# A change to a kernel

A Trainium2 kernel in raw Bass. Each change is traced through the code before it is run; then its result is given, and at the end why.

## The inputs

From the reference program:

~~~python
kernel_name = 'mk_macaron_d2_jaxref_r8_13ceb9'
~~~

The reference program's inputs, by name, type and shape:

~~~text
L0_attn_x: float32 [8, 256, 128]
L0_attn_w_qkv: float32 [384, 128]
L0_attn_b_qkv: float32 [384]
L0_attn_w_lepe: float32 [128, 1, 3]
L0_attn_b_lepe: float32 [128]
L0_ffn_router_w: float32 [64, 128]
L0_ffn_w_gate: float32 [64, 128, 96]
L0_ffn_w_up: float32 [64, 128, 96]
L0_ffn_w_down: float32 [64, 96, 128]
L0_ffn_ws_gate_up: float32 [128, 192]
L0_ffn_ws_down: float32 [96, 128]
L1_attn_Wq: float32 [128, 1024]
L1_attn_bq: float32 [1024]
L1_attn_Wk: float32 [128, 1024]
L1_attn_Wv: float32 [128, 1024]
L1_attn_Wproj: float32 [1024, 128]
L1_attn_bproj: float32 [128]
L1_attn_Wr: float32 [128, 160]
L1_attn_br: float32 [160]
L1_attn_b_nd: float32 [10, 128]
L1_ffn_Wg: float32 [128, 8]
L1_ffn_bg: float32 [8]
L1_ffn_W1: float32 [8, 128, 512]
L1_ffn_b1: float32 [8, 512]
L1_ffn_W2: float32 [8, 512, 128]
L1_ffn_b2: float32 [8, 128]
~~~

## The kernel

This version passes the check below. Parts that the changes do not touch are left out, as marked.

~~~python
from contextlib import ExitStack
import numpy as np
import concourse.bass as bass
from concourse import mybir
F32 = mybir.dt.float32
BF16 = mybir.dt.bfloat16
I32 = mybir.dt.int32
F32R = mybir.dt.float32r
ALU = mybir.AluOpType
ACT = mybir.ActivationFunctionType
AX = mybir.AxisListType
ds = bass.ds
P = 128
BATCH = 8
SEQ = 256
TOKENS = BATCH * SEQ
TILES = TOKENS // P
BLOCK = 512
EPS = 1e-5
E0, TOP0, F0, CAPACITY = 64, 8, 96, 64
# ... lines 21 to 23 left out
    def __init__(self, sem, start=0):
        self.sem, self.n = sem, start
    def on(self, ins):
        self.n += 1
        ins.then_inc(self.sem, 1)
        return self.n
class Core:
# ... lines 31 to 40 stand in the diff
    nc, ctx = core.nc, core.ctx
    core.x = ctx.enter_context(nc.sbuf_tensor("x", [P, TILES, P], F32))
    core.ident = ctx.enter_context(nc.sbuf_tensor("ident", [P, P], F32))
    core.identb = ctx.enter_context(nc.sbuf_tensor("identb", [P, P], BF16))
    core.tri = ctx.enter_context(nc.sbuf_tensor("tri", [P, P], BF16))
    core.ones = ctx.enter_context(nc.sbuf_tensor("ones", [P, P], BF16))
    core.psum = ctx.enter_context(nc.psum_tensor("psum", [P, 8, 512], F32))
    core.bank = [core.psum[:, i, :] for i in range(8)]
    core.const_filled = core.sem("const_filled")
    core.const_ready = core.sem("const_ready")
    def pool(eng):
        eng.memset(core.ident[:, :], 0.0).then_inc(core.const_filled, 1)
        eng.memset(core.identb[:, :], 0.0).then_inc(core.const_filled, 1)
        eng.memset(core.tri[:, :], 1.0).then_inc(core.const_filled, 1)
        eng.memset(core.ones[:, :], 1.0).then_inc(core.const_ready, 1)
        eng.wait_ge(core.const_filled, 3)
        for m in (core.ident, core.identb):
            eng.affine_select(out=m[:, :], in_=m[:, :], compare_op=ALU.not_equal, fill=1.0,
                              base=0, pattern=[[-1, P]], channel_multiplier=1).then_inc(core.const_ready, 1)
        eng.affine_select(out=core.tri[:, :], in_=core.tri[:, :], compare_op=ALU.is_ge, fill=0.0,
                          base=0, pattern=[[1, P]], channel_multiplier=-1).then_inc(core.const_ready, 1)
    return pool
class LayerNorm:
    def __init__(self, core, ctx, name):
        nc = core.nc
        self.core = core
        sb = lambda n, s, d=F32: ctx.enter_context(nc.sbuf_tensor(f"{name}_{n}", s, d))
        self.xn = sb("xn", [P, TILES, P])
        self.xnT = sb("xnT", [P, TOKENS])
# ... lines 70 to 79 left out
        self.xn_ready = core.sem(f"{name}_xn_ready")
        self.turned = core.sem(f"{name}_turned")
        self.xnT_ready = core.sem(f"{name}_xnT_ready")
    def vector(self, dve):
        c = Chain(self.chain)
        def step(ins):
            dve.wait_ge(c.sem, c.on(ins))
# ... lines 87 to 94 left out
        dve.tensor_scalar(ve, self.mean_var[:, :, 1], EPS, None, ALU.add).then_inc(self.var_ready, 1)
# ... lines 96 to 101 left out
        for t in range(TILES):
            dve.tensor_scalar(self.xn[:, t, :], x[:, t, :], self.mean_var[:, t, 0:1], self.rstd[:, t:t + 1],
                              ALU.subtract, ALU.mult).then_inc(self.xn_ready, 1)
    def tensor(self, pe):
        for t in range(TILES):
            pe.wait_ge(self.xn_ready, t + 1)
# ... lines 108 to 111 left out
    def scalar(self, act):
        act.wait_ge(self.var_ready, 1)
        act.activation(self.std[:, :], self.ve[:, :], ACT.Sqrt).then_inc(self.std_ready, 1)
        for q in range(4):
            act.wait_ge(self.turned, q + 1)
            act.activation(self.xnT[:, 512 * q:512 * q + 512], self.ps[q][:, :], ACT.Copy).then_inc(self.xnT_ready, 1)
# ... lines 118 to 126 left out
def mixture_one(core, name, ctx, w):
    nc = core.nc
    sb = lambda n, s, d=F32: ctx.enter_context(nc.sbuf_tensor(f"{name}_{n}", s, d))
    ln = LayerNorm(core, ctx, name)
    bank = core.bank
    NB = TOKENS // BLOCK
    SLOTS = 2
# ... lines 134 to 152 left out
    weight = sb("weight", [P, TILES, E1])
    wrest = sb("wrest", [P, TILES, E1])
    wpart = sb("wpart", [P, TILES, W3], BF16)
# ... lines 156 to 167 left out
    sem = lambda n: core.sem(f"{name}_{n}")
    loaded = sem("loaded")
# ... lines 170 to 196 left out
    def sync(sp):
        sp.dma_start(wg[:, :], w["Wg"]).then_inc(loaded, 16)
        sp.dma_start(bg[:, :], w["bg"].unsqueeze(0).to_broadcast([P, E1])).then_inc(loaded, 16)
        sp.dma_start(b1[:, :, :], w["b1"]).then_inc(loaded, 16)
        for i in range(3):
            sp.dma_start(b2[E1 * i:E1 * i + E1, :], w["b2"]).then_inc(loaded, 16)
# ... lines 203 to 208 left out
    def gpsimd(pool):
# ... lines 210 to 214 left out
        pool.affine_select(out=lower[:, :, :], in_=lower[:, :, :], compare_op=ALU.is_gt, fill=0.0,
                           base=0, pattern=[[1, E1], [-1, E1]], channel_multiplier=0).then_inc(consts, 1)
        for i in range(3):
            pool.wait_ge(filled, 2 + i)
            pool.affine_select(out=select[:, :, :], in_=select[:, :, :], compare_op=ALU.not_equal, fill=1.0,
                               base=-E1 * i, pattern=[[-1, E1], [0, P]], channel_multiplier=1).then_inc(filled, 1)
        for e in range(E1):
            pool.wait_ge(w_high, e + 1)
            for full, high, low in ((w1, w1h, w1l), (w2, w2h, w2l)):
                rest_part(pool, low[:, e, :], full[:, e % RAW, :], high[:, e, :]).then_inc(w_rest, 1)
        def rest(b, e):
# ... lines 226 to 236 left out
    def tensor(pe):
        ln.tensor(pe)
        pe.wait_ge(loaded, 6 * 16)
        for q in range(4):
            pe.wait_ge(ln.xnT_ready, q + 1)
# ... lines 242 to 253 left out
        def spread(b, e):
            pe.wait_ge(h_weighted, b * (E1 * FC1) + (e * FC1 + FC1))
            pe.matmul(ps_w[e % 2], select[:, e, :], wT[:, ds(b * BLOCK, BLOCK)], start=True, stop=True).then_inc(w_spread, 1)
# ... lines 257 to 270 left out
        def turn(b):
            pe.wait_ge(y_copied, b + 2)
            pe.wait_ge(y_added, b + 1)
            for t in range(4):
                last = pe.transpose(ps_t[:, P * t:P * t + P], yT[:, P * t:P * t + P], core.ident[:, :])
            last.then_inc(y_turned, 1)
        pe.sem_inc(relu_done, 4)
        pe.sem_inc(down_done, SLOTS)
        pe.sem_inc(h_weighted, 2 * FC1)
        pe.sem_inc(y_copied, 1)
        pe.sem_inc(y_turned, 1)
        pe.sem_inc(y_added, 1)
# ... lines 283 to 309 left out
    def scalar(act):
        def copy(out, in_):
            return act.activation(out, in_, ACT.Copy)
        def high_parts(experts):
            for e in experts:
                act.wait_ge(w_loaded[e], 32)
                high_part(copy, w1h[:, e, :], w1[:, e % RAW, :])
                high_part(copy, w2h[:, e, :], w2[:, e % RAW, :]).then_inc(w_high, 1)
        ln.scalar(act)
        act.wait_ge(ln.xnT_ready, 4)
        high_part(copy, xh[:, :], ln.xnT[:, :]).then_inc(x_cut, 1)
# ... lines 321 to 329 left out
        def copy_out(b):
            act.wait_ge(down_done, b * E1 + (E1 + SLOTS))
            act.wait_ge(y_turned, b + 1)
            act.activation(yT[:, :], ps_y, ACT.Copy).then_inc(y_copied, 1)
# ... lines 334 to 337 left out
        for q in range(4):
            act.wait_ge(wT_turned, q + 1)
            act.activation(wT[0:W3, BLOCK * q:BLOCK * q + BLOCK], bank[4 + q].bitcast(BF16)[0:W3, 0:BLOCK],
                           ACT.Copy).then_inc(wT_ready, 1)
# ... lines 342 to 348 left out
    def vector(dve):
        ln.vector(dve)
        c_ = Chain(chain)
        def step(ins):
            dve.wait_ge(c_.sem, c_.on(ins))
# ... lines 354 to 359 left out
        dve.tensor_tensor(logit[:, :, :], logit[:, :, :], bcast(total, E1), ALU.subtract).then_inc(shifted, 1)
        dve.wait_ge(x_cut, 1)
        rest_part(dve, xl[:, :], ln.xnT[:, :], xh[:, :]).then_inc(x_cut, 1)
# ... lines 363 to 381 left out
        dve.wait_ge(loaded, 6 * 16)
        for value, rest, parts in (
                (weight[:, :, :], wrest[:, :, :], [wpart[:, :, E1 * i:E1 * i + E1] for i in range(3)]),
                (b2[:, :], b2rest[:, :], [b2part[0:W3, i, :] for i in range(3)])):
# ... lines 386 to 389 left out
        dve.sem_inc(weights_ready, 1)
        def weigh_and_cut(b, e):
            at = b * (E1 * FC1)
            dve.wait_ge(w_spread, b * E1 + (e + 1))
            def weigh(c):
                dve.wait_ge(relu_done, at + (e * FC1 + c + 5))
                hc = h[:, e % SLOTS, c, :]
                dve.tensor_tensor(hc, hc, ps_w[e % 2], ALU.mult).then_inc(h_weighted, 1)
            def cut(c):
                dve.wait_ge(h_weighted, at + (e * FC1 + c + 1 + 2 * FC1))
                high_part(dve.tensor_copy, hh[:, e % SLOTS, c, :], h[:, e % SLOTS, c, :]).then_inc(h_high, 1)
            weigh(0)
            for c in range(FC1):
                if c + 1 < FC1:
                    weigh(c + 1)
                cut(c)
            dve.wait_ge(h_high, at + (e * FC1 + FC1))
            c = FC1 - 1
            rest_part(dve, hl[:, e % SLOTS, c, :], h[:, e % SLOTS, c, :], hh[:, e % SLOTS, c, :]).then_inc(rest_dve, 1)
        def add(b):
            dve.wait_ge(y_turned, b + 2)
            xb = core.x[:, ds(b * 4, 4), :]
            dve.tensor_tensor(xb, xb, ps_t.rearrange("p (t n) -> p t n", n=P), ALU.add).then_inc(y_added, 1)
        for e in range(LAG):
            weigh_and_cut(0, e)
        def block(b, first, last):
            for e in range(E1):
                if not last or e + LAG < E1:
                    weigh_and_cut(*following(b, e))
                if e == 0 and not first:
                    add(b - 1)
        block(0, True, False)
        with dve.Fori(0, NB - 2) as i:
            block(i + 1, False, False)
        block(NB - 1, False, True)
        add(NB - 1)
    return dict(sync=sync, gpsimd=gpsimd, tensor=tensor, scalar=scalar, vector=vector)
def mixture_zero(core, name, ctx, w):
    nc = core.nc
    sb = lambda n, s, d=F32: ctx.enter_context(nc.sbuf_tensor(f"{name}_{n}", s, d))
    ln = LayerNorm(core, ctx, name)
    bank = core.bank
    PAIRS = E0 // 2
    WP = 4
    WE = 4
    WSLOTS = 10
    QUADS = E0 // WE
    CE = BLOCK // CAPACITY
# ... lines 438 to 447 stand in the diff
    repl = sb("repl", [P, TILES, E0])
    mask = sb("mask", [P, TILES, E0], BF16)
    weight = sb("weight", [P, TILES, E0])
    base = sb("base", [P, TILES, E0])
    place = sb("place", [P, TILES + 1, E0], BF16)
# ... lines 453 to 469 stand in the diff
    hidden = sb("hidden", [P, 2, 2, F0])
    hiddenT = sb("hiddenT", [F0, 2, 2 * P])
    YRING = 2
    ys = sb("ys", [P, YRING * WP, P])
# ... lines 474 to 481 stand in the diff
    exp_done = sem("exp_done")
    mask_ready = sem("mask_ready")
    counted = sem("counted")
    chain = sem("chain")
    count_ready = sem("count_ready")
    weights_ready = sem("weights_ready")
    rounded = sem("rounded")
    cut = sem("cut")
    sh_gu = sem("sh_gu")
    sh_silu = sem("sh_silu")
    sh_h = sem("sh_h")
    sh_y = sem("sh_y")
    sh_added = sem("sh_added")
    s_made = [sem(f"s_made{i}") for i in range(2)]
# ... lines 496 to 502 stand in the diff
    h_ready = sem("h_ready")
    h_turned = sem("h_turned")
    hT_ready = sem("hT_ready")
    y_done = sem("y_done")
# ... lines 507 to 520 stand in the diff
        return bank[5 + q % 2][0:F0, 0:2 * P]
    def ys_group(g):
        return ys[:, WP * (g % YRING):WP * (g % YRING) + WP, :]
    def y_bank(g):
        return bank[2 + g % 2]
    def sync(sp):
        sp.dma_start(wr[:, :], w["router"]).then_inc(loaded, 16)
        sp.dma_start(wsgu[:, :], w["ws_gate_up"]).then_inc(loaded, 16)
        sp.dma_start(wsd[:, :], w["ws_down"]).then_inc(loaded, 16)
# ... lines 530 to 535 stand in the diff
            sp.dma_start(wd[s][:, :, :], w["down"][:, WE * q:WE * q + WE, :]).then_inc(w_loaded[s], 16)
# ... lines 537 to 546 stand in the diff
            rest_part(pool, ypart[:, p, 1, :], ys_group(g), ypart[:, p, 0, :]).then_inc(y_cut, 1)
    def tensor(pe):
        ln.tensor(pe)
        pe.wait_ge(loaded, 64)
        for q in range(4):
            pe.wait_ge(ln.xnT_ready, q + 1)
            for i in range(4 * q, 4 * q + 4):
                last = pe.matmul(bank[4 + i // 8][:, E0 * (i % 8):E0 * (i % 8) + E0], ln.xnT[:, P * i:P * i + P],
                                 wr[:, :], start=True, stop=True)
        last.then_inc(logits_done, 1)
        def shared(q):
            gate, up = bank[2 * (q % 2)], bank[2 * (q % 2) + 1]
            xq = ln.xnT[:, BLOCK * q:BLOCK * q + BLOCK]
# ... lines 560 to 576 left out
            m = mask[:, 8 * h:8 * h + 8, :].rearrange("p t e -> p (t e)")
            pe.matmul(bank[4 + h], core.tri[:, :], m, start=True, stop=True)
            last = pe.matmul(bank[6 + h], core.ones[:, :], m, start=True, stop=True)
        last.then_inc(counted, 1)
        shared_out(2)
        shared(3)
# ... lines 583 to 618 stand in the diff
            for j in range(2):
                for i in range(2):
                    at = P * (2 * q + j) + CAPACITY * i
                    last = pe.matmul(gate_up_bank(q)[CAPACITY * i:CAPACITY * i + CAPACITY, j, :],
                                     XT[:, at:at + CAPACITY], wgu[s][:, 2 * j + i, :], start=True, stop=True)
            last.then_inc(gu_done, 1)
        def turn_hidden(q):
# ... lines 626 to 628 left out
            for j in range(2):
                last = pe.transpose(turned_bank(q)[:, P * j:P * j + P], hidden[:, q % 2, j, :], core.ident[:, :])
            last.then_inc(h_turned, 1)
        def down(q):
            g = q // 2
            pe.wait_ge(hT_ready, q + 1)
            if q % 2 == 0 and g >= 2:
                pe.wait_ge(ys_ready, g - 1)
            for j in range(2):
                for i in range(2):
                    at = P * (2 * (q % 2) + j)
                    last = pe.matmul(y_bank(g)[CAPACITY * i:CAPACITY * i + CAPACITY, at:at + P],
# ... lines 641 to 718 stand in the diff
            act.activation(gate[:, q % 2, :, :], gate_up_bank(q)[:, :, 0:F0], ACT.Silu).then_inc(silu_done, 1)
            if q >= 4 and q % 2 == 0:
# ... lines 721 to 731 stand in the diff
        def step(ins):
            dve.wait_ge(c.sem, c.on(ins))
        def shared_hidden(q):
            dve.wait_ge(sh_silu, q + 1)
            if q >= 2:
                dve.wait_ge(sh_y, q - 1)
            dve.tensor_tensor(hT[:, q % 2, :], act_s[:, q % 2, :], bank[2 * (q % 2) + 1][0:F0, :],
                              ALU.mult).then_inc(sh_h, 1)
        def shared_add(q):
            dve.wait_ge(sh_y, q + 1)
# ... lines 742 to 747 stand in the diff
            lg = bank[4 + h].rearrange("p (t e) -> p t e", e=E0)
            step(dve.tensor_reduce(most[:, 8 * h:8 * h + 8], lg, AX.X, ALU.max))
            step(dve.tensor_tensor(ex[:, 8 * h:8 * h + 8, :], lg, bcast(most[:, 8 * h:8 * h + 8], E0), ALU.subtract))
        dve.sem_inc(shifted, 1)
        dve.wait_ge(exp_done, 1)
        for i in range(TILES):
# ... lines 754 to 760 left out
        dve.sem_inc(mask_ready, 1)
        shared_hidden(1)
        shared_add(0)
        step(dve.scalar_tensor_tensor(weight[:, :, :], repl[:, :, :], 0.0, ex[:, :, :], ALU.is_lt, ALU.mult))
        step(dve.tensor_reduce(den, top[:, :, :], AX.X, ALU.add))
        step(dve.reciprocal(den, den))
        step(dve.tensor_scalar(den, den, 0.5, None, ALU.mult))
        step(dve.tensor_tensor(weight[:, :, :], weight[:, :, :], bcast(den, E0), ALU.mult))
        dve.sem_inc(weights_ready, 1)
        shared_hidden(2)
        shared_add(1)
        dve.wait_ge(counted, 1)
        step(dve.memset(base[:, 0, :], 0.0))
        for i in range(TILES - 1):
            tot = bank[6 + i // 8][:, E0 * (i % 8):E0 * (i % 8) + E0]
# ... lines 776 to 782 stand in the diff
        for h in range(2):
            cum = bank[4 + h].rearrange("p (t e) -> p t e", e=E0)
            bh = base[:, 8 * h:8 * h + 8, :]
            step(dve.tensor_tensor(bh, bh, cum, ALU.add))
        step(dve.scalar_tensor_tensor(base[:, :, :], base[:, :, :], float(CAPACITY), base[:, :, :], ALU.is_le, ALU.mult))
        step(dve.tensor_tensor(place[:, 0:TILES, :], base[:, :, :], mask[:, :, :], ALU.mult))
        dve.sem_inc(count_ready, 1)
        shared_add(3)
# ... lines 791 to 815 stand in the diff
                dve.wait_ge(h_turned, q - 1)
            dve.tensor_tensor(hidden[:, q % 2, :, :], gate[:, q % 2, :, :], gate_up_bank(q)[:, :, F0:2 * F0],
                              ALU.mult).then_inc(h_ready, 1)
        def take_turned(q):
            dve.wait_ge(h_turned, q + 1)
# ... lines 821 to 823 left out
        def take_outputs(g):
            dve.wait_ge(y_done, 2 * g + 2)
            p = slice(WP * g, WP * g + WP)
            if g >= YRING:
                dve.wait_ge(y_cut, g - YRING + 1)
            dve.tensor_tensor(ys_group(g), y_bank(g).rearrange("p (q n) -> p q n", n=P), bcast(wslot[:, p], P),
                              ALU.mult).then_inc(ys_ready, 1)
        for q in range(QUADS + 1):
            if q < QUADS:
                take_hidden(q)
            if q >= 1:
                take_turned(q - 1)
# ... lines 836 to 856 stand in the diff
VW = 32
def attention_zero(core, name, ctx, w):
    nc = core.nc
    sb = lambda n, s, d=F32: ctx.enter_context(nc.sbuf_tensor(f"{name}_{n}", s, d))
    ln = LayerNorm(core, ctx, name)
    bank = core.bank
    SCALE = float(1.0 / np.sqrt(D0))
# ... lines 864 to 874 left out
    rest = sb("rest", [P, 2, 4, P])
    part = [sb(f"part{i}", [P, 2, TILES, P], BF16) for i in range(3)]
    V = sb("V", [P, TILES, P])
    vT = sb("vT", [P, BLOCK])
    lT = sb("lT", [P, TOKENS])
# ... lines 880 to 891 left out
    loaded = core.sem(f"{name}_loaded")
# ... lines 893 to 901 left out
    rounded = core.sem(f"{name}_rounded")
# ... lines 903 to 907 left out
    st_ready = core.sem(f"{name}_st_ready")
# ... lines 909 to 926 left out
    def sync(sp):
        sp.dma_start(wqkv[:, :, :], w["w_qkv"]).then_inc(loaded, 16)
        sp.dma_start(bqkv[:, :, :], w["b_qkv"].unsqueeze(0).to_broadcast([P, 3, P])).then_inc(loaded, 16)
        sp.dma_start(bv[:, :], w["b_v"]).then_inc(loaded, 16)
        sp.dma_start(wl[:, :], w["w_lepe"]).then_inc(loaded, 16)
        sp.dma_start(bl[:, :], w["b_lepe"]).then_inc(loaded, 16)
        sp.dma_start(cos[:, :, :], w["rope_cos"]).then_inc(loaded, 16)
        sp.dma_start(sin[:, :, :], w["rope_sin"]).then_inc(loaded, 16)
    def gpsimd(pool):
# ... lines 936 to 944 left out
        pool.affine_select(out=select[:, :, :], in_=select[:, :, :], compare_op=ALU.not_equal, fill=1.0, base=0,
                           pattern=[[-1, H0], [0, P]], channel_multiplier=1).then_inc(filled, 1)
        pool.wait_ge(filled, 8)
        pool.affine_select(out=select[:, :, :], in_=select[:, :, :], compare_op=ALU.not_equal, fill=1.0, base=-H0,
                           pattern=[[-1, H0], [0, P]], channel_multiplier=1).then_inc(consts, 1)
        pool.wait_ge(consts, 4)
        pool.wait_ge(loaded, 7 * 16)
        for q in range(4):
            for i, out in enumerate((rest[:, :, :, :], part[2][:, :, 4 * q:4 * q + 4, :])):
                pool.wait_ge(rounded, 2 * q + (i + 1))
                rounds = part[i][:, :, 4 * q:4 * q + 4, :]
                before = (z, rest)[i]
# ... lines 957 to 987 left out
    def tensor(pe):
        def turn_stack(b, s, v, ahead=1):
# ... lines 990 to 993 left out
            if v >= ahead or ahead == 1:
                pe.wait_ge(st_ready, b * UNITS + (v + 2 - ahead))
# ... lines 996 to 1000 left out
        def scores_by_query(b, s, m):
            h, qt = 2 * (m // 2), m % 2
            if h % HG == 0 and qt == 0:
                pe.wait_ge(st_ready, b * UNITS + (2 * (h // HG) + 3))
# ... lines 1005 to 1076 left out
        pe.wait_ge(loaded, 7 * 16)
        for q in range(4):
            pe.wait_ge(ln.xnT_ready, q + 1)
            if q:
                pe.wait_ge(qkv_read, q)
            for i in range(3):
                for t in range(4):
                    at = P * (4 * q + t)
# ... lines 1085 to 1091 left out
            if q == 3:
                pe.wait_ge(ln.xnT_ready, 4)
                pe.sem_inc(st_ready, 1)
# ... lines 1095 to 1098 left out
        pe.sem_inc(max_done, 1)
        pe.sem_inc(p_ready, 2)
        pe.sem_inc(pv_done, 2)
        pe.sem_inc(o_ready, 1)
        pe.sem_inc(o_added, 1)
        pe.sem_inc(l_added, 1)
        pe.sem_inc(shift_ready, 1)
        pe.wait_ge(st_ready, UNITS + 1)
# ... lines 1107 to 1116 left out
    def scalar(act):
        def copy(out, in_):
            return act.activation(out, in_, ACT.Copy)
        def take_turned(b, s, v, ahead=1):
# ... lines 1121 to 1123 left out
            copy(turned[s][a][:, HG * g:HG * g + HG, :],
                 out.rearrange("p (h n) -> p h n", n=SEQ)).then_inc(st_ready, 1)
# ... lines 1126 to 1136 left out
        for q in range(4):
# ... lines 1138 to 1143 left out
            act.activation(part[0][:, :, 4 * q:4 * q + 4, :], z[:, :, :, :], ACT.Copy).then_inc(rounded, 1)
            act.wait_ge(rest_ready, 2 * q + 1)
            act.activation(part[1][:, :, 4 * q:4 * q + 4, :], rest[:, :, :, :], ACT.Copy).then_inc(rounded, 1)
# ... lines 1147 to 1158 left out
    def vector(dve):
        ln.vector(dve)
        c = Chain(chain)
        def step(ins):
            dve.wait_ge(c.sem, c.on(ins))
        dve.wait_ge(loaded, 7 * 16)
        for q in range(4):
# ... lines 1166 to 1174 left out
            dve.sem_inc(qkv_read, 1)
# ... lines 1176 to 1185 left out
            dve.sem_inc(vT_ready, 1)
# ... lines 1187 to 1202 left out
            dve.sem_inc(rot_ready, 1)
# ... lines 1204 to 1210 left out
        def split_maxima(b, s):
# ... lines 1212 to 1215 left out
            dve.tensor_tensor(mparts[:, :, H0:2 * H0], negmax[:, :, :], mparts[:, :, 0:H0],
                              ALU.subtract).then_inc(parts_ready, 1)
# ... lines 1218 to 1220 left out
        def add_convolution(b):
            dve.wait_ge(l_turned, b + 1)
            xb = core.x[:, ds(b * 2, 2), :]
            dve.tensor_tensor(xb, xb, bank[7][:, 0:SEQ].rearrange("p (t n) -> p t n", n=P), ALU.add).then_inc(l_added, 1)
# ... lines 1225 to 1227 left out
        def finish_group(b, s, g):
# ... lines 1229 to 1232 left out
            dve.tensor_tensor(attn[:, :, :, :], o[:, :, :, 0:D0], bcast(rden[:, :, :], D0), ALU.mult).then_inc(o_scaled, 1)
# ... lines 1234 to 1236 left out
            xg = core.x[:, ds(b * 2, 2), HG * D0 * g:HG * D0 * g + HG * D0]
            dve.tensor_tensor(xg, xg, attn[:, :, :, :].rearrange("p t j d -> p t (j d)"), ALU.add).then_inc(o_added, 1)
# ... lines 1239 to 1272 left out
def attention_one(core, name, ctx, w):
    nc = core.nc
    sb = lambda n, s, d=F32: ctx.enter_context(nc.sbuf_tensor(f"{name}_{n}", s, d))
    ln = LayerNorm(core, ctx, name)
    bank = core.bank
# ... lines 1278 to 1299 left out
    SLOTS = 4
# ... lines 1301 to 1305 left out
    sums = sb("sums", [P, SLOTS, 2])
# ... lines 1307 to 1316 left out
    loaded = core.sem(f"{name}_loaded")
# ... lines 1318 to 1346 left out
    def at(b, kind):
# ... lines 1348 to 1353 left out
        which, j = kind
# ... lines 1355 to 1393 left out
    def gpsimd(pool):
# ... lines 1395 to 1401 left out
        def split(b):
            if b >= 2:
                pool.wait_ge(piece_done, (b - 1) * PIECES)
            full, high, rest = ln.xnT[:, SEQ * b:SEQ * b + SEQ], xs[0][:, b % 2, :], xs[1][:, b % 2, :]
# ... lines 1406 to 1422 left out
    def tensor(pe):
# ... lines 1424 to 1426 left out
        def piece(b, kind):
# ... lines 1428 to 1451 left out
            else:
                t, half = j // 2, j % 2
# ... lines 1454 to 1479 left out
        def turn(b, c):
            for i in range(2):
                n = b * H1 + 2 * c + i
                pe.wait_ge(pn_ready, n + 1)
                if n >= 2:
                    pe.wait_ge(pT_ready, n - 1)
                for j in range(3):
                    last = pe.transpose(bank[2 + i][:, P * j:P * j + P], pr[:, n % SLOTS, P * j:P * j + P],
                                        core.ident[:, :])
                last.then_inc(p_turned, 1)
        def values(b, c):
# ... lines 1491 to 1500 left out
            for kt, keys, queries in ((0, slice(0, SEQ), slice(0, SEQ)), (1, slice(SEQ, 3 * P), slice(P, SEQ))):
                for i in range(2):
                    h = 2 * c + i
                    last = pe.matmul(o[D1 * i:D1 * i + D1, queries], V[s][:, kt, D1 * h:D1 * h + D1],
                                     PT[:, (2 * m + i) % TSLOTS, keys], start=(kt == 0), stop=(kt == 1),
                                     skip_group_check=True)
# ... lines 1507 to 1534 left out
    def store_piece(eng, is_act, b, kind):
        which, j = kind
# ... lines 1537 to 1539 left out
        copy = (lambda dst, src: eng.activation(dst, src, ACT.Copy)) if is_act else eng.tensor_copy
# ... lines 1541 to 1545 left out
        elif which == "G":
            q, c, half = j // 4, (j % 4) // 2, j % 2
# ... lines 1548 to 1557 left out
        else:
            t, half = j // 2, j % 2
# ... lines 1560 to 1569 left out
        for raw, parts in cuts:
# ... lines 1571 to 1606 left out
    def vector(dve):
# ... lines 1608 to 1610 left out
        for i, (raw, parts) in enumerate(cuts):
# ... lines 1612 to 1617 left out
        def logits(b, h):
# ... lines 1619 to 1625 left out
            S = bank[h % 2]
# ... lines 1627 to 1638 left out
        def add(b):
# ... lines 1640 to 1658 left out
        core = Core(nc, ctx)
# ... lines 1660 to 1718 left out
    step = np.exp(np.arange(0, D0, 2, dtype=np.float32) * np.float32(-np.log(10000.0) / D0))
# ... lines 1720 to 1748 left out
    for name, value in laid.items():
# ... lines 1750 to 1755 left out
~~~

## The check

Each version is built for the chip and then run in the instruction-level simulator with its race detector on. The run must end, and the outputs must be finite and agree with the reference within bounds. A version can fail by a data race, a semaphore race, a deadlock, NaN or inf, wrong values, a read of memory that it has not written, or a refusal by the build. The simulator fills memory that was never written with NaN and refuses most reads of bytes that still belong to an earlier tile.

## Change 1, to the kernel above

~~~diff
--- before.py
+++ after.py
@@ -31,10 +31,20 @@
     def __init__(self, nc, ctx):
         self.nc, self.ctx = nc, ctx
         self.stage_sems = []
+        self.indirect_sems = [ctx.enter_context(nc.semaphore(f"indirect{i}")) for i in range(8)]
+        self.indirect_counts = [0] * 8
     def sem(self, name):
         s = self.ctx.enter_context(self.nc.semaphore(name))
         self.stage_sems.append(s)
         return s
+    def indirect(self, totals):
+        own = [(self.indirect_sems[i], self.indirect_counts[i]) for i in range(len(totals))]
+        for i, n in enumerate(totals):
+            self.indirect_counts[i] += n
+        return own
+def wait_sent(eng, sent, n):
+    sem, before = sent
+    eng.wait_ge(sem, before + n)
 def bcast(ap, n):
     return ap.unsqueeze(len(ap.shape)).to_broadcast(list(ap.shape) + [n])
 def constants(core):
@@ -438,10 +448,12 @@
     CHUNKS = E0 // CE
     HALF = CHUNKS // 2
     RING = 4
+    GROUP = 4
     wr = sb("wr", [P, E0])
     wsgu = sb("wsgu", [P, 2 * F0])
     wsd = sb("wsd", [F0, P])
     number = sb("number", [P, CAPACITY])
+    numbers = sb("numbers", [P, CAPACITY, CE], BF16)
     wgu = [sb(f"wgu{i}", [P, WE, 2 * F0]) for i in range(WSLOTS)]
     wd = [sb(f"wd{i}", [F0, WE, P]) for i in range(WSLOTS)]
     ex = sb("ex", [P, TILES, E0])
@@ -453,17 +465,21 @@
     top = sb("top", [P, TILES, TOP0])
     col = sb("col", [P, 2, TILES])
     room = sb("room", [1, 2, TILES])
-    count_f = sb("count_f", [1, 1])
-    count = sb("count", [1, 1], I32)
+    count_f = sb("count_f", [1, 2])
+    count = sb("count", [1, 2], I32)
+    tokens = sb("tokens", [P, GROUP * P])
+    token_f = sb("token_f", [P, PAIRS])
     zeros = sb("zeros", [P, BLOCK], BF16)
-    xpart = sb("xpart", [P, 3, TILES, P], BF16)
-    xrest = sb("xrest", [P, TILES, P])
-    wpart = sb("wpart", [P, TILES, E0, 3], BF16)
+    COLS = 5
+    wpart = sb("wpart", [P, TILES, E0, COLS], BF16)
     wrest = sb("wrest", [P, TILES, E0])
     S = sb("S", [P, RING, BLOCK], BF16)
+    wnow = sb("wnow", [P, RING, CE, COLS], BF16)
+    token = sb("token", [P, PAIRS], I32)
+    xg = sb("xg", [P, PAIRS - TILES, P])
     XT = sb("XT", [P, E0 * CAPACITY])
-    wboth = sb("wboth", [P, PAIRS, 2])
     wslot = sb("wslot", [P, PAIRS])
+    tile_of = sb("tile_of", [P, HALF * WP])
     act_s = sb("act_s", [F0, 2, BLOCK])
     hT = sb("hT", [F0, 2, BLOCK])
     gate = sb("gate", [P, 2, 2, F0])
@@ -474,8 +490,14 @@
     ypart = sb("ypart", [P, PAIRS, 2, P])
     ST = sb("ST", [P, RING, BLOCK])
     summed = sb("summed", [P, P])
+    xn_dram = nc.dram_tensor(f"{name}_xn_dram", [TOKENS, P], F32)
     sem = lambda n: core.sem(f"{name}_{n}")
     loaded = sem("loaded")
+    xn_stored = sem("xn_stored")
+    numbered = sem("numbered")
+    tokens_ready = sem("tokens_ready")
+    xg_loaded = core.indirect([16 * WP] * CHUNKS)
+    xg_turned = sem("xg_turned")
     filled = sem("filled")
     logits_done = sem("logits_done")
     shifted = sem("shifted")
@@ -496,7 +518,6 @@
     s_used = [sem(f"s_used{i}") for i in range(2)]
     gathered = sem("gathered")
     xt_ready = sem("xt_ready")
-    wslot_ready = sem("wslot_ready")
     w_loaded = [sem(f"w_loaded{i}") for i in range(WSLOTS)]
     gu_done = sem("gu_done")
     silu_done = sem("silu_done")
@@ -507,14 +528,22 @@
     ys_ready = sem("ys_ready")
     y_rounded = sem("y_rounded")
     y_cut = sem("y_cut")
-    c_made = sem("c_made")
-    c_turned = sem("c_turned")
-    st_ready = sem("st_ready")
-    combined = sem("combined")
+    st_made = sem("st_made")
+    st_used = sem("st_used")
+    shifted_on = sem("shifted_on")
     sum_read = sem("sum_read")
     x_added = sem("x_added")
-    three_parts = ((ln.xn[:, :, :], xrest[:, :, :], [xpart[:, i, :, :] for i in range(3)]),
-                   (weight[:, :, :], wrest[:, :, :], [wpart[:, :, :, i] for i in range(3)]))
+    wparts = [wpart[:, :, :, i] for i in range(3)]
+    def expert_slots(slot, i):
+        return S[:, slot, :].rearrange("p (n e) -> p e n", e=CE)[:, i, :]
+    def gathered_rows(p):
+        return ln.xn[:, p, :] if p < TILES else xg[:, p - TILES, :]
+    def token_bank(half):
+        return bank[4 + half]
+    def sum_bank(t):
+        return bank[t // 2][:, 2 * P * (t % 2):2 * P * (t % 2) + 2 * P]
+    def xg_bank(k):
+        return bank[(7, 4)[k % 2]]
     def gate_up_bank(q):
         return bank[q % 2][:, 0:4 * F0].rearrange("p (j n) -> p j n", n=2 * F0)
     def turned_bank(q):
@@ -530,6 +559,9 @@
         sp.dma_start(number[:, :], w["slot_number"].unsqueeze(0).to_broadcast([P, CAPACITY])).then_inc(loaded, 16)
         for q in range(QUADS):
             s = q % WSLOTS
+            if q == WSLOTS:
+                sp.wait_ge(ln.xn_ready, TILES)
+                sp.dma_start(xn_dram[:, :].rearrange("(t p) d -> p t d", p=P), ln.xn[:, :, :]).then_inc(xn_stored, 16)
             if q >= WSLOTS:
                 sp.wait_ge(y_done, q - WSLOTS + 1)
             sp.dma_start(wgu[s][:, :, :], w["gate_up"][:, WE * q:WE * q + WE, :]).then_inc(w_loaded[s], 16)
@@ -537,10 +569,21 @@
     def gpsimd(pool):
         pool.memset(zeros[:, :], 0.0).then_inc(filled, 1)
         pool.memset(place[:, TILES, :], 0.0).then_inc(filled, 1)
-        for i, (value, rest, parts) in enumerate(three_parts):
-            for k, (full, out) in enumerate(((value, rest), (rest, parts[2]))):
-                pool.wait_ge(rounded, 2 * i + (k + 1))
-                pool.tensor_tensor(out, full, parts[k], ALU.subtract).then_inc(cut, 1)
+        pool.iota(tokens[:, :], [[1, GROUP * P]], base=0, channel_multiplier=0,
+                  allow_small_or_imprecise_dtypes=True).then_inc(numbered, 1)
+        pool.iota(wpart[:, :, :, 3], [[0, TILES], [0, E0]], base=0, channel_multiplier=1,
+                  allow_small_or_imprecise_dtypes=True).then_inc(numbered, 1)
+        pool.iota(wpart[:, :, :, 4], [[1, TILES], [0, E0]], base=0, channel_multiplier=0,
+                  allow_small_or_imprecise_dtypes=True).then_inc(numbered, 1)
+        for k, (full, out) in enumerate(((weight[:, :, :], wrest[:, :, :]), (wrest[:, :, :], wparts[2]))):
+            pool.wait_ge(rounded, k + 1)
+            pool.tensor_tensor(out, full, wparts[k], ALU.subtract).then_inc(cut, 1)
+        pool.wait_ge(xn_stored, 16)
+        for p in range(PAIRS):
+            pool.wait_ge(tokens_ready, p // (HALF * WP) + 1)
+            pool.indirect_dma_start(gathered_rows(p), None, xn_dram[:, :],
+                                    bass.IndirectOffsetOnAxis(ap=token[:, p:p + 1], axis=0), bounds_check=TOKENS - 1,
+                                    oob_is_err=False).then_inc(xg_loaded[p // WP][0], 16)
         for g in range(PAIRS // WP):
             pool.wait_ge(y_rounded, g + 1)
             p = slice(WP * g, WP * g + WP)
@@ -583,36 +626,37 @@
         shared_out(3)
         pe.wait_ge(sh_added, 4)
         pe.wait_ge(filled, 2)
+        pe.wait_ge(numbered, 3)
         pe.wait_ge(cut, 2)
         pe.wait_ge(count_ready, 1)
         n = pe.value_load(count[0:1, 0:1], min_val=1, max_val=TILES)
         lhs0 = zeros[:, 0:P]
-        pe.matmul(bank[4], lhs0, zeros[:, :], start=True, stop=False, skip_group_check=True)
-        pe.wait_ge(cut, 4)
         for half in range(2):
-            for k in range(HALF):
-                if half:
-                    pe.wait_ge(xt_ready, k + 1)
-                pe.matmul(bank[k], lhs0, zeros[:, :], start=True, stop=False, skip_group_check=True)
+            pe.matmul(token_bank(half), lhs0, zeros[:, :], start=True, stop=False, skip_group_check=True)
             pe.sem_inc(s_used[half], RING)
             with pe.Fori(0, n) as t:
                 for k in range(HALF):
                     pe.wait_ge(s_made[half], t * HALF + (k + 1))
-                    for i in range(3):
-                        pe.matmul(bank[k], xpart[:, i, ds(t, 1), :].rearrange("p t n -> p (t n)"), S[:, k, :],
-                                  start=False, stop=False, skip_group_check=True)
                     for j in range(WP):
-                        p = (half * HALF + k) * WP + j
-                        rhs = wpart[:, ds(t, 1), 2 * p:2 * p + 2, :].rearrange("p t e i -> p (t e i)")
-                        last = pe.matmul(bank[4][:, 6 * p:6 * p + 6], S[:, k, P * j:P * j + P], rhs,
-                                         start=False, stop=False, skip_group_check=True)
+                        for i in range(2):
+                            at = COLS * (k * WP + j)
+                            last = pe.matmul(token_bank(half)[CAPACITY * i:CAPACITY * i + CAPACITY, at:at + COLS],
+                                             expert_slots(k, 2 * j + i), wnow[:, k, 2 * j + i, :], start=False, stop=False,
+                                             skip_group_check=True)
                     last.then_inc(s_used[half], 1)
-            for k in range(HALF):
-                pe.matmul(bank[k], lhs0, zeros[:, :], start=False, stop=True, skip_group_check=True).then_inc(gathered, 1)
-        pe.matmul(bank[4], lhs0, zeros[:, :], start=False, stop=True, skip_group_check=True).then_inc(gathered, 1)
-        pe.wait_ge(xt_ready, 2 * HALF)
+            pe.matmul(token_bank(half), lhs0, zeros[:, :], start=False, stop=True, skip_group_check=True).then_inc(gathered, 1)
+        pe.wait_ge(tokens_ready, 2)
+        def turn_tokens(k):
+            wait_sent(pe, xg_loaded[k], 16 * WP)
+            if k >= 2:
+                pe.wait_ge(xt_ready, k - 1)
+            for j in range(WP):
+                last = pe.transpose(xg_bank(k)[:, P * j:P * j + P], gathered_rows(WP * k + j), core.ident[:, :])
+            last.then_inc(xg_turned, 1)
         def gate_up(q):
             s = q % WSLOTS
+            if q % 2 == 0:
+                pe.wait_ge(xt_ready, q // 2 + 1)
             pe.wait_ge(w_loaded[s], 32 * (q // WSLOTS + 1))
             if q >= 2:
                 pe.wait_ge(h_ready, q - 1)
@@ -641,78 +685,65 @@
                                      hiddenT[:, q % 2, P * j + CAPACITY * i:P * j + CAPACITY * i + CAPACITY],
                                      wd[q % WSLOTS][:, 2 * j + i, :], start=True, stop=True)
             last.then_inc(y_done, 1)
+        turn_tokens(0)
         for q in range(QUADS + 2):
+            if q % 2 == 0 and q // 2 + 1 < CHUNKS:
+                turn_tokens(q // 2 + 1)
             if q < QUADS:
                 gate_up(q)
             if 1 <= q < QUADS + 1:
                 turn_hidden(q - 1)
             if q >= 2:
                 down(q - 2)
-        pe.wait_ge(wslot_ready, 1)
         pe.wait_ge(ys_ready, PAIRS // WP)
-        pe.sem_inc(combined, RING)
+        groups = pe.value_load(count[0:1, 1:2], min_val=1, max_val=TILES // GROUP)
+        pe.sem_inc(st_used, RING)
         pe.sem_inc(sum_read, 1)
-        pe.sem_inc(c_turned, RING)
-        pe.sem_inc(st_ready, RING)
-        with pe.Fori(0, n) as t:
-            def turn(k):
-                pe.wait_ge(c_made, t * CHUNKS + (k + 1))
-                pe.wait_ge(st_ready, t * CHUNKS + (k + 1))
-                for j in range(WP):
-                    last = pe.transpose(bank[k % RING].bitcast(BF16)[:, P * j:P * j + P],
-                                        S[:, k % RING, P * j:P * j + P], core.identb[:, :])
-                last.then_inc(c_turned, 1)
-            def combine(k):
-                pe.wait_ge(st_ready, t * CHUNKS + (k + RING + 1))
-                pe.wait_ge(y_cut, k + 1)
-                if k == 0:
-                    pe.wait_ge(sum_read, t + 1)
-                for j in range(WP):
-                    p = k * WP + j
-                    last = pe.matmul(bank[6][:, 0:2 * P], ST[:, k % RING, P * j:P * j + P].bitcast(F32R),
+        with pe.Fori(0, groups) as g:
+            for p in range(PAIRS):
+                pe.wait_ge(st_made, g * PAIRS + (p + 1))
+                if p % WP == 0:
+                    pe.wait_ge(y_cut, p // WP + 1)
+                if p == 0:
+                    pe.wait_ge(sum_read, g + 1)
+                    for b in range(2):
+                        pe.matmul(bank[b], lhs0, zeros[:, :], start=True, stop=False, skip_group_check=True)
+                for t in range(GROUP):
+                    last = pe.matmul(sum_bank(t), ST[:, p % RING, P * t:P * t + P].bitcast(F32R),
                                      ypart[:, p, :, :].rearrange("p i n -> p (i n)").bitcast(F32R),
-                                     start=(p == 0), stop=(p == PAIRS - 1))
-                last.then_inc(combined, 1)
-            turn(0)
-            turn(1)
-            for k in range(CHUNKS):
-                if k + 2 < CHUNKS:
-                    turn(k + 2)
-                combine(k)
+                                     start=False, stop=(p == PAIRS - 1), skip_group_check=True)
+                last.then_inc(st_used, 1)
     def scalar(act):
         def copy(out, in_):
             return act.activation(out, in_, ACT.Copy)
         ln.scalar(act)
-        act.wait_ge(ln.xn_ready, TILES)
-        copy(xpart[:, 0, :, :], ln.xn[:, :, :]).then_inc(rounded, 1)
         act.wait_ge(shifted, 1)
         act.activation(ex[:, :, :], ex[:, :, :], ACT.Exp).then_inc(exp_done, 1)
-        def round_part(i, k):
-            value, rest, parts = three_parts[i]
+        def round_part(k):
             if k == 1:
-                act.wait_ge(cut, 2 * i + 1)
-            copy(parts[k], (value, rest)[k]).then_inc(rounded, 1)
+                act.wait_ge(cut, 1)
+            copy(wparts[k], (weight, wrest)[k][:, :, :]).then_inc(rounded, 1)
         for q in range(4):
             act.wait_ge(sh_gu, q + 1)
             if q >= 2:
                 act.wait_ge(sh_h, q - 1)
             act.activation(act_s[:, q % 2, :], bank[2 * (q % 2)][0:F0, :], ACT.Silu).then_inc(sh_silu, 1)
             if q == 1:
-                round_part(0, 1)
                 act.wait_ge(weights_ready, 1)
-                round_part(1, 0)
+                round_part(0)
             if q == 2:
-                round_part(1, 1)
-        act.wait_ge(count_ready, 1)
-        n = act.value_load(count[0:1, 0:1], min_val=1, max_val=TILES)
-        for k in range(2 * HALF):
-            act.wait_ge(gathered, k + 1)
-            act.activation(XT[:, BLOCK * k:BLOCK * k + BLOCK], bank[k % HALF], ACT.Copy).then_inc(xt_ready, 1)
+                round_part(1)
+        def take_tokens(k):
+            act.wait_ge(xg_turned, k + 1)
+            act.activation(XT[:, BLOCK * k:BLOCK * k + BLOCK], xg_bank(k), ACT.Copy).then_inc(xt_ready, 1)
         def round_outputs(g):
             act.wait_ge(ys_ready, g + 1)
             p = slice(WP * g, WP * g + WP)
             high_part(copy, ypart[:, p, 0, :], ys_group(g)).then_inc(y_rounded, 1)
+        take_tokens(0)
         for q in range(QUADS):
+            if q % 2 == 0 and q // 2 + 1 < CHUNKS:
+                take_tokens(q // 2 + 1)
             act.wait_ge(gu_done, q + 1)
             if q >= 2:
                 act.wait_ge(h_ready, q - 1)
@@ -721,11 +752,6 @@
                 round_outputs(q // 2 - 2)
         round_outputs(PAIRS // WP - 2)
         round_outputs(PAIRS // WP - 1)
-        with act.Fori(0, n) as t:
-            for k in range(CHUNKS):
-                act.wait_ge(c_turned, t * CHUNKS + (k + RING + 1))
-                act.wait_ge(combined, t * CHUNKS + (k + 1))
-                copy(ST[:, k % RING, :].bitcast(F32R), bank[k % RING].bitcast(BF16)[:, 0:BLOCK]).then_inc(st_ready, 1)
     def vector(dve):
         ln.vector(dve)
         c = Chain(chain)
@@ -742,6 +768,8 @@
             xq = core.x[:, 4 * q:4 * q + 4, :]
             dve.scalar_tensor_tensor(xq, bank[2 * (q % 2)].rearrange("p (t n) -> p t n", n=P), 0.5, xq,
                                      ALU.mult, ALU.add).then_inc(sh_added, 1)
+        dve.wait_ge(loaded, 64)
+        step(dve.tensor_copy(numbers[:, :, :], bcast(number[:, :], CE)))
         most, den = (col[:, i, :] for i in range(2))
         dve.wait_ge(logits_done, 1)
         for h in range(2):
@@ -776,7 +804,9 @@
             step(dve.tensor_tensor(base[:, i + 1, :], base[:, i, :], tot, ALU.add))
         step(dve.tensor_reduce(room[:, 0, :], base[0:1, :, :], AX.X, ALU.min))
         step(dve.tensor_scalar(room[:, 1, :], room[:, 0, :], float(CAPACITY), None, ALU.is_lt))
-        step(dve.tensor_reduce(count_f[:, :], room[:, 1, :], AX.X, ALU.add))
+        dve.tensor_reduce(count_f[:, 0:1], room[:, 1, :], AX.X, ALU.add)
+        step(dve.tensor_reduce(count_f[:, 1:2], room[:, 1, :].rearrange("p (g t) -> p g t", t=GROUP)[:, :, 0], AX.X,
+                               ALU.add))
         step(dve.tensor_copy(count[:, :], count_f[:, :]))
         shared_add(2)
         shared_hidden(3)
@@ -791,25 +821,27 @@
         dve.wait_ge(sh_added, 4)
         n = dve.value_load(count[0:1, 0:1], min_val=1, max_val=TILES)
         def make_chunk(t, k, slot):
-            return dve.tensor_tensor(S[:, slot, :].rearrange("p (t e n) -> p t e n", t=1, n=CAPACITY),
-                                     bcast(place[:, ds(t, 1), CE * k:CE * k + CE], CAPACITY),
-                                     number[:, :].unsqueeze(1).unsqueeze(1).to_broadcast([P, 1, CE, CAPACITY]),
-                                     ALU.is_equal)
+            return dve.tensor_tensor(S[:, slot, :].rearrange("p (t n e) -> p t n e", t=1, e=CE),
+                                     place[:, ds(t, 1), CE * k:CE * k + CE].unsqueeze(2)
+                                     .to_broadcast([P, 1, CAPACITY, CE]),
+                                     numbers[:, :, :].unsqueeze(1), ALU.is_equal)
         for half in range(2):
-            if half:
-                dve.wait_ge(gathered, HALF)
+            dve.wait_ge(cut, 2)
+            dve.wait_ge(numbered, 3)
             with dve.Fori(0, n) as t:
                 for k in range(HALF):
                     dve.wait_ge(s_used[half], t * HALF + (k + 1))
+                    e = (half * HALF + k) * CE
+                    dve.tensor_copy(wnow[:, k, :, :].unsqueeze(1), wpart[:, ds(t, 1), e:e + CE, :])
                     make_chunk(t, half * HALF + k, k).then_inc(s_made[half], 1)
-        dve.wait_ge(gathered, 2 * HALF + 1)
-        step(dve.tensor_reduce(wboth[:, :, :], bank[4][:, 0:6 * PAIRS].rearrange("p (q e i) -> p q e i", e=2, i=3),
-                               AX.X, ALU.add))
-        for i in range(2):
-            own = slice(CAPACITY * i, CAPACITY * i + CAPACITY)
-            last = dve.tensor_copy(wslot[own, :], wboth[own, :, i])
-        step(last)
-        dve.sem_inc(wslot_ready, 1)
+            dve.wait_ge(gathered, half + 1)
+            pairs = slice(half * HALF * WP, (half + 1) * HALF * WP)
+            sums = token_bank(half)[:, 0:HALF * WP * COLS].rearrange("p (q i) -> p q i", i=COLS)
+            step(dve.tensor_copy(tile_of[:, :], sums[:, :, 4]))
+            dve.scalar_tensor_tensor(token[:, pairs], tile_of[:, :], float(P), sums[:, :, 3], ALU.mult, ALU.add)
+            dve.scalar_tensor_tensor(token_f[:, pairs], tile_of[:, :], float(P), sums[:, :, 3], ALU.mult, ALU.add)
+            dve.tensor_reduce(wslot[:, pairs], sums[:, :, 0:3], AX.X, ALU.add).then_inc(tokens_ready, 1)
+        dve.wait_ge(tokens_ready, 2)
         def take_hidden(q):
             dve.wait_ge(silu_done, q + 1)
             if q >= 2:
@@ -836,21 +868,23 @@
             if q >= 4 and q % 2 == 0:
                 take_outputs(q // 2 - 2)
         take_outputs(PAIRS // WP - 1)
-        dve.wait_ge(c_turned, RING)
-        for k in range(RING):
-            make_chunk(0, k, k).then_inc(c_made, 1)
-        with dve.Fori(0, n) as t:
-            for k in range(RING, CHUNKS + RING):
-                dve.wait_ge(c_turned, t * CHUNKS + (k + 1))
-                ahead = k // CHUNKS
-                make_chunk(t + ahead, k % CHUNKS, k % RING).then_inc(c_made, 1)
-            dve.wait_ge(combined, t * CHUNKS + (CHUNKS + RING))
-            dve.tensor_reduce(summed[:, :], bank[6][:, 0:2 * P].rearrange("p (i n) -> p n i", i=2), AX.X,
-                              ALU.add).then_inc(sum_read, 1)
-            dve.wait_ge(sum_read, t + 2)
-            xt = core.x[:, ds(t, 1), :].rearrange("p t n -> p (t n)")
-            dve.tensor_tensor(xt, xt, summed[:, :], ALU.add).then_inc(x_added, 1)
-            dve.wait_ge(x_added, t + 1)
+        groups = dve.value_load(count[0:1, 1:2], min_val=1, max_val=TILES // GROUP)
+        with dve.Fori(0, groups) as g:
+            for p in range(PAIRS):
+                dve.wait_ge(st_used, g * PAIRS + (p + 1))
+                dve.tensor_scalar(ST[:, p % RING, :].bitcast(F32R), tokens[:, :], token_f[:, p:p + 1], None,
+                                  ALU.is_equal).then_inc(st_made, 1)
+            dve.wait_ge(st_made, g * PAIRS + PAIRS)
+            dve.tensor_scalar(token_f[:, :], token_f[:, :], -float(GROUP * P), None, ALU.add).then_inc(shifted_on, 1)
+            dve.wait_ge(st_used, g * PAIRS + (PAIRS + RING))
+            xg4 = core.x[:, ds(g * GROUP, GROUP), :]
+            sums = core.psum[:, 0:2, :].rearrange("p b (t i n) -> p (b t) i n", t=2, i=2)
+            dve.tensor_tensor(xg4, xg4, sums[:, :, 0, :], ALU.add).then_inc(x_added, 1)
+            dve.wait_ge(x_added, g * 2 + 1)
+            dve.wait_ge(shifted_on, g + 1)
+            dve.tensor_tensor(xg4, xg4, sums[:, :, 1, :], ALU.add).then_inc(x_added, 1)
+            dve.wait_ge(x_added, g * 2 + 2)
+            dve.sem_inc(sum_read, 1)
     return dict(sync=sync, gpsimd=gpsimd, tensor=tensor, scalar=scalar, vector=vector)
 H0, D0 = 16, 8
 HG = 4
~~~

### Trace

1. Hunks in order.
- `Core`: 8 semaphores outside `stage_sems`, cumulative counts, `wait_sent`.
- Buffers: `xpart`, `xrest`, `wboth` go; `numbers`, `tokens`, `token_f`, `wnow`, `token`, `xg`, `tile_of` come; `wpart` gets 5 columns; `count` gets 2.
- Names: `xn_dram`; semaphores `xn_stored`, `numbered`, `tokens_ready`, `xg_loaded`, `xg_turned`, `st_made`, `st_used`, `shifted_on`; helpers over banks 4/5 (tokens), 0/1 (sums), 7/4 (`xg_bank`).
- sync: stores `ln.xn` at q == 10. gpsimd: three iotas, two cuts, 32 gathers.
- tensor: index matmuls into banks 4/5, `turn_tokens`, new combine into banks 0/1. scalar: `take_tokens`; ST copies removed.
- vector: `numbers`, group count, `make_chunk` layout, `wnow`, token arithmetic, ST made on this engine, two adds into `core.x`.

2. Space. Removed per partition: 12288 + 8192 + 6144 (old `wpart`) + 256 = 26880 bytes. Added: 10240 + 1024 + 2048 + 128 + 320 + 128 + 8192 + 64 = 22144, plus a few bytes. SBUF shrinks. Semaphores rise by 8 + 7 - 5 = 10 against the 256 on the core, of which some are reserved; the total is in omitted lines and cannot be formed.

3. Sizes: CE = 8, CHUNKS = 8, HALF = 4, PAIRS = 32, QUADS = 16. Pool: `tokens` holds 0..511 in F32; column 3 holds the partition 0..127 and column 4 the tile 0..15, both exact in BF16. Each iota increments `numbered`, and both tensor and vector wait for 3, the total.

4. Cuts. Scalar rounds part 0 after `weights_ready`; pool waits `rounded` 1, writes `wrest`, `cut` = 1; scalar waits `cut` 1 and writes part 1, `rounded` = 2; pool writes part 2, `cut` = 2. `dve.wait_ge(cut, 2)` therefore covers all three parts by transitivity. No leftover wait for 4 remains: `pe.wait_ge(cut, 4)` is removed.

5. `numbers`: `dve.wait_ge(loaded, 64)` matches four DMAs of 16, then `step`. `make_chunk` views S as [P,1,64,8], `place` as [P,1,1,8] broadcast, `numbers` as [P,1,64,8]; shapes agree. `expert_slots` reads the same bytes as [P,8,64], expert i at stride 8. Order agrees with the writer.

6. `count_f`: the first reduce has no `step`; does `tensor_copy(count, count_f)` read it early? The step waits on the second reduce, and VectorE's queue is strict FIFO by the Trainium skill's PSUM page. The second's completion follows the first's. The second reduces tiles 0, 4, 8, 12, giving ceil(n/4), since room only shrinks along tiles.

7. Index loop, half 0. `s_used[0]` starts at 4; vector waits t*4 + k + 1: t=0 passes for 1..4; t=1, k=0 needs 5, given by the last matmul of t=0, k=0, which has read S and `wnow` slot 0. The last trip t=15, k=3 needs 64, reached after t=14, k=3 (4+60). `wnow` is written before `make_chunk` on the same queue, so `s_made` covers both. Half 1 reuses slots: `s_used[1]` gets 4 by a sequencer increment that does not prove the reads of half 0's last trip. `dve.wait_ge(gathered, half + 1)` closes that: the closing matmul carries the increment and matmuls complete in order.

8. Accumulation. A `start=True` zero matmul covers all 128 partitions and 512 columns of bank 4 or 5, and later matmuls use `start=False`, so bits are set everywhere. Outputs: 64 partitions at 64*i, columns 5*(4k+j), at most 80. Previous use of banks 4/5 is the counts, read before `count_ready`.

9. Token arithmetic. `tile_of` is stepped before use; tile*128 + partition goes to `token` (I32) and `token_f`; `wslot` sums three parts. `tokens_ready` sits on the last of these in FIFO. An empty slot gives token 0 with weight 0: a harmless gather and a zero contribution. Vector reads bank 4 while tensor may open bank 5, a different bank.

10. Gathers. Does writing `ln.xn[:, p, :]` destroy rows still being stored? `pool.wait_ge(xn_stored, 16)` closes it, and the store itself waits `ln.xn_ready` 16. The LayerNorm transposes finished before logits, hence before `tokens_ready`. p = 0..15 waits 1, p = 16..31 waits 2; `xg` index runs 0..15. Does a store behind q == 10 starve? It precedes the `y_done` wait in the queue, so no cycle.

11. `xg_loaded[k]`: four DMAs of 16, wait `before + 64`, the total for that semaphore; no partial value is used, which respects the DMA page's warning about shared semaphores.

12. `turn_tokens`: k=0 bank 7, k=1 bank 4, k=2 bank 7 after `xt_ready` 1 (chunk 0 copied), k=7 bank 4 after `xt_ready` 6 (chunk 5). `tokens_ready` 2 frees banks 4 and 5. Scalar does chunk 0, then chunk 1 before silu 0; tensor turns 0, 1, then `gate_up(0)`. At q=14 neither has a chunk 8. `gate_up(q)` needs `xt_ready` q//2+1; XT columns 256q lie in chunk q//2; slot 64i+n of pair p belongs to expert 2p+i on both sides. Other banks in this phase are 0-3, 5, 6: disjoint.

13. Pool order: all gathers precede the `y_cut` loop. Gathers need no outputs, so `take_outputs(2)` waiting `y_cut` 1 still progresses.

14. Combine. `st_used` starts at 4; vector p waits 32g+p+1. g=0, p=4 needs 5: tensor's p=0 done, slot 0 free. g=1, p=0 needs 33 = 4+29, p=28 done, slot 0. Tensor waits `st_made` 32g+p+1. Sums go to bank t//2, half t%2, after zero matmuls with `start=True`; banks 0/1 were released before `ys_ready` 8.

15. `token_f` is shifted in place: `st_made` 32g+32 orders earlier reads, `shifted_on` g+1 precedes the next g's reads. Vector waits `st_used` 32g+36, all matmuls done. Each add has one PSUM input; `(b t)` merges strides 512 and 256 correctly. The two adds are ordered by `x_added` 2g+1 and 2g+2. `sum_read` follows that wait, and tensor at g=1 needs 2, so zeroing cannot precede the reads.

16. Values: gathers and one-hot products are exact, and high plus low are both added. The removed scalar loop's waits (`combined`, `c_turned`) served only the removed copies.

17. Weighing. No printed line leads to a fault. The riskiest access is the gather overwriting `ln.xn`, closed by `pool.wait_ge(xn_stored, 16)`. What remains is the semaphore total and builder rules for the new operand forms, both unseen. The forecast is a pass.

Verdict before the run: it passes the check (chance of passing: 84 in 100).

### Result

The version passed the check. It also gave the right result on a Trainium2 chip.

## Why change 1 passed

A near version failed with a semaphore race:

~~~text
SemaphoreRace: Pool (I-1074) drains, which waits for semaphore $100 indirect0 to reach 128, the software DGE's count for the DMAs it queued on it, but the semaphore is at 64 after being decremented or cleared without a dma_reset: on hardware Pool is still waiting (dma_reset the semaphore before clearing it).
~~~

From that version to this one:

~~~diff
--- before.py
+++ after.py
@@ -33,12 +33,17 @@
         self.stage_sems = []
         self.indirect_sems = [ctx.enter_context(nc.semaphore(f"indirect{i}")) for i in range(8)]
+        self.indirect_counts = [0] * 8
     def sem(self, name):
         s = self.ctx.enter_context(self.nc.semaphore(name))
         self.stage_sems.append(s)
         return s
-    def indirect(self, n):
-        own = self.indirect_sems[:n]
-        self.stage_sems.extend(own)
+    def indirect(self, totals):
+        own = [(self.indirect_sems[i], self.indirect_counts[i]) for i in range(len(totals))]
+        for i, n in enumerate(totals):
+            self.indirect_counts[i] += n
         return own
+def wait_sent(eng, sent, n):
+    sem, before = sent
+    eng.wait_ge(sem, before + n)
 def bcast(ap, n):
     return ap.unsqueeze(len(ap.shape)).to_broadcast(list(ap.shape) + [n])
@@ -492,5 +497,5 @@
     numbered = sem("numbered")
     tokens_ready = sem("tokens_ready")
-    xg_loaded = core.indirect(CHUNKS)
+    xg_loaded = core.indirect([16 * WP] * CHUNKS)
     xg_turned = sem("xg_turned")
     filled = sem("filled")
@@ -579,5 +584,5 @@
             pool.indirect_dma_start(gathered_rows(p), None, xn_dram[:, :],
                                     bass.IndirectOffsetOnAxis(ap=token[:, p:p + 1], axis=0), bounds_check=TOKENS - 1,
-                                    oob_is_err=False).then_inc(xg_loaded[p // WP], 16)
+                                    oob_is_err=False).then_inc(xg_loaded[p // WP][0], 16)
         for g in range(PAIRS // WP):
             pool.wait_ge(y_rounded, g + 1)
@@ -643,5 +648,5 @@
         pe.wait_ge(tokens_ready, 2)
         def turn_tokens(k):
-            pe.wait_ge(xg_loaded[k], 16 * WP)
+            wait_sent(pe, xg_loaded[k], 16 * WP)
             if k >= 2:
                 pe.wait_ge(xt_ready, k - 1)
@@ -702,8 +707,10 @@
                 if p == 0:
                     pe.wait_ge(sum_read, g + 1)
+                    for b in range(2):
+                        pe.matmul(bank[b], lhs0, zeros[:, :], start=True, stop=False, skip_group_check=True)
                 for t in range(GROUP):
                     last = pe.matmul(sum_bank(t), ST[:, p % RING, P * t:P * t + P].bitcast(F32R),
                                      ypart[:, p, :, :].rearrange("p i n -> p (i n)").bitcast(F32R),
-                                     start=(p == 0), stop=(p == PAIRS - 1), skip_group_check=True)
+                                     start=False, stop=(p == PAIRS - 1), skip_group_check=True)
                 last.then_inc(st_used, 1)
     def scalar(act):
~~~

The place most easily broken is the gather semaphores' life across stages. `core.indirect` hands the same `indirect{i}` semaphores to every stage that asks, and the software DGE keeps its own count on each. In the near version `self.stage_sems.extend(own)` put them among the semaphores that a stage clears (the clearing code is left out). Each use adds 16 * 4 = 64. The message's 128 against 64 fits two uses with a plain clear between them: likely a second mixture stage. The rule comes from the message: such a semaphore must not be cleared between two uses without a dma_reset, since Pool's drain after the second use would still wait.

This version keeps them outside `stage_sems`, counts on in `self.indirect_counts`, and waits with `eng.wait_ge(sem, before + n)`: 64 at the first use, 128 at the second.

The near version also had `start=(p == 0)` on two sums per bank. By the Trainium skill's PSUM page, the second start clears the first sum's bits, so its p = 0 term would be overwritten at p = 1. That run's message does not show it (not run on a chip). The zero matmuls with `start=True`, then `start=False`, close it.

The trace in hindsight. The forecast was right. Step 11 holds the deciding wait, "wait `before + 64`", and step 1 noted the semaphores "outside `stage_sems`"; no step asks why, what a second stage finds in them, or what a clear would do. The real risk is thus closed only by its arithmetic. Step 14 closes the shared-bank sums with the zero matmuls. Recounted: 26880 and 22144 bytes, 10 semaphores, `s_used` 64 = 4+60, `st_used` 33 = 4+29, `xt_ready` 6 at k = 7 all hold. Step 17 names the `ln.xn` overwrite as riskiest; the near run points to the semaphore instead. The result settles its doubts over the semaphore total and operand forms. Steps 2, 8 and 10 rest partly on left-out lines.

To carry over. When a change adds software-DGE gathers whose semaphores are shared by several stages, check whether the stage's clear reaches them, and, where nothing resets them between stages, that each wait adds the count from earlier uses.
